# A change to a kernel

A Trainium2 kernel in Tile for eight cores. Each change is traced through the code before it is run; then its result is given, and at the end why.

## The inputs

From the reference program:

~~~python
kernel_name = 'mk_adj_resnorm_d1_adj_r2_7db58c'
_drawn_inputs = setup_float32
def setup_float32(seed: int=0):
    np.random.seed(seed)
    _w = jnp.asarray
    def _rec_inputs():
        import jax
        import jax.numpy as jnp
        _gk = jax.random.key(0)
        x = -0.0004039 + 1 * jax.random.normal(jax.random.fold_in(_gk, 1), (64, 128, 384), jnp.float32)
        _w = (1.0 + jnp.arange(128, dtype=jnp.float32)) ** (-0.5)
        _w = _w / _w.mean()
        _pij = jnp.clip(0.015625 * _w[:, None] * _w[None, :], 0.0, 1.0)
        _a = jax.random.uniform(jax.random.fold_in(_gk, 2), (64, 128, 128)) < _pij
        _af = _a.astype(jnp.float32)
        adj = _af
        return (x, adj)
    x, adj = _rec_inputs()
    def _L0_gnn_setup():
        import jax, jax.numpy as jnp
        import numpy as np
        B, S, H, L = (32, 256, 384, 2)
        def _layer_norm(z, a, b, eps=0.001):
            mu = jnp.mean(z, axis=-1, keepdims=True)
            sigma = jnp.std(z, axis=-1, keepdims=True, ddof=1)
            return (z - mu) / (sigma + eps) * a + b
        key = jax.random.key(0)
        ks = jax.random.split(key, 6)
        hidden_state = jax.random.normal(ks[0], (B, S, H), dtype=jnp.float32)
        adjacency_matrix = (jax.random.uniform(ks[1], (B, S, S)) < 0.2).astype(jnp.float32)
        W_left = 0.05 * jax.random.normal(ks[2], (L, H, H), dtype=jnp.float32)
        W_right = 0.05 * jax.random.normal(ks[3], (L, H, H), dtype=jnp.float32)
        W_lin = 0.05 * jax.random.normal(ks[4], (L, H, H), dtype=jnp.float32)
        b_lin = jnp.zeros((L, H), dtype=jnp.float32)
        ln_a = jnp.ones((L, H), dtype=jnp.float32)
        ln_b = jnp.zeros((L, H), dtype=jnp.float32)
        return {'hidden_state': hidden_state, 'adjacency_matrix': adjacency_matrix, 'W_left': W_left, 'W_right': W_right, 'W_lin': W_lin, 'b_lin': b_lin, 'ln_a': ln_a, 'ln_b': ln_b}
    _L0_gnn_all = _L0_gnn_setup()
    _L0_gnn_in = {k: v for k, v in _L0_gnn_all.items() if k in ('W_left', 'W_right', 'W_lin', 'b_lin', 'ln_a', 'ln_b')}
    del _L0_gnn_all
    return {'x': x, 'adj': adj, 'L0_gnn_W_left': _L0_gnn_in['W_left'], 'L0_gnn_W_right': _L0_gnn_in['W_right'], 'L0_gnn_W_lin': _L0_gnn_in['W_lin'], 'L0_gnn_b_lin': _L0_gnn_in['b_lin'], 'L0_gnn_ln_a': _L0_gnn_in['ln_a'], 'L0_gnn_ln_b': _L0_gnn_in['ln_b']}
def setup_float32(seed=0):
    import zlib
    import numpy as np
    out = dict(_drawn_inputs(seed))
    spreads = {'L0_gnn_b_lin': (0.0, 0.1), 'L0_gnn_ln_a': (1.0, 0.2), 'L0_gnn_ln_b': (0.0, 0.1)}
    factors = {}
    for name, (base, spread) in spreads.items():
        noise = np.random.default_rng([zlib.crc32(name.encode()), seed]).standard_normal(out[name].shape)
        drawn = base * np.exp(spread * noise) if base else spread * noise
        out[name] = jnp.asarray(drawn.astype(out[name].dtype))
    for name, factor in factors.items():
        out[name] = (out[name] * factor).astype(out[name].dtype)
    return out
def setup_inputs():
    return {k: jnp.asarray(v).astype(jnp.bfloat16) for k, v in setup_float32(0).items()}
~~~

## The kernel

This version passes the check below.

~~~python
import math
import concourse.bass as bass
from concourse import mybir
from concourse.libnrt import PhysicalAddress, get_dma_mask_from_physical, logical_to_physical_core_id
F32 = mybir.dt.float32
BF = mybir.dt.bfloat16
ALU = mybir.AluOpType
ACT = mybir.ActivationFunctionType
ENG = mybir.EngineType
H = 384
KC = 3
G = 8
NP = 4
TEMPER = math.sqrt(float(H))
def input_shard_spec():
    ax = ("core_a", "core_b", "hbm")
    return {"x": (ax, None, None), "adj": (ax, None, None)}
def kernel(tc, ins, outs):
    nc = tc.nc
    x, adj, out = ins["x"], ins["adj"], outs[0]
    w_left, w_right, w_lin = ins["L0_gnn_W_left"], ins["L0_gnn_W_right"], ins["L0_gnn_W_lin"]
    b_lin, ln_a, ln_b = ins["L0_gnn_b_lin"], ins["L0_gnn_ln_a"], ins["L0_gnn_ln_b"]
    from contextlib import ExitStack
    with ExitStack() as es:
        const = es.enter_context(tc.tile_pool(name="const", bufs=1))
        work = es.enter_context(tc.tile_pool(name="work", bufs=2))
        psp = es.enter_context(tc.tile_pool(name="psp", bufs=2, space=bass.MemoryType.PSUM))
        psh = es.enter_context(tc.tile_pool(name="psh", bufs=2, space=bass.MemoryType.PSUM))
        psu = es.enter_context(tc.tile_pool(name="psu", bufs=1, space=bass.MemoryType.PSUM))
        psc = es.enter_context(tc.tile_pool(name="psc", bufs=2, space=bass.MemoryType.PSUM))
        pst = es.enter_context(tc.tile_pool(name="pst", bufs=1, space=bass.MemoryType.PSUM))
        wz = const.tile([128, 256], BF, name="wz")
        ident = const.tile([128, 128], BF, name="ident")
        tri = const.tile([128, 128], F32, name="tri")
        ones = const.tile([128, 1], BF, name="ones")
        row1 = const.tile([1, 128], BF, name="row1")
        cm = const.tile([128, 2, 2], F32, name="cm")
        half = const.tile([128, 2, 2], F32, name="half")
        nc.vector.memset(wz[:], 0.0)
        nc.vector.memset(ones[:], 1.0)
        nc.vector.memset(row1[:], 1.0)
        nc.vector.memset(half[:, 0], 0.5)
        nc.vector.memset(half[:, 1], -0.5)
        nc.vector.memset(cm[:, :, 0], -1.0 / (H * math.sqrt(H)))
        nc.vector.memset(cm[:, :, 1], 1.0 / H)
        nc.gpsimd.memset(ident[:], 1.0)
        nc.gpsimd.affine_select(out=ident[:], in_=ident[:], pattern=[[-1, 128]], compare_op=ALU.is_equal,
                                fill=0.0, base=0, channel_multiplier=1)
        nc.gpsimd.memset(tri[:], 1.0)
        nc.gpsimd.affine_select(out=tri[:], in_=tri[:], pattern=[[1, 128]], compare_op=ALU.is_gt,
                                fill=0.0, base=0, channel_multiplier=-1)
        xs = [const.tile([128, 2, H], BF, name=f"x{q}") for q in range(NP)]
        adjs = [const.tile([128, 2, 128], BF, name=f"adj{q}") for q in range(NP)]
        wl = [const.tile([128, KC, H], BF, name=f"wl{l}") for l in range(2)]
        wr = [const.tile([128, KC, H], BF, name=f"wr{l}") for l in range(2)]
        wn = [const.tile([128, KC, H], BF, name=f"wn{l}") for l in range(2)]
        wt = [const.tile([128, KC, H], BF, name=f"wt{l}") for l in range(2)]
        def ld_x(q):
            nc.sync.dma_start(out=xs[q][:], in_=x[2 * q:2 * q + 2].rearrange("g p h -> p g h"))
        def ld_adj(q):
            (nc.scalar if q == 0 else nc.sync).dma_start(out=adjs[q][:], in_=adj[2 * q:2 * q + 2].rearrange("g p h -> p g h"))
        def ld_w(eng, t, w, l):
            eng.dma_start(out=t[l][:], in_=w[l].rearrange("(c p) h -> p c h", p=128))
        ld_x(0)
        ld_w(nc.scalar, wl, w_left, 0)
        ld_w(nc.sync, wr, w_right, 0)
        ld_adj(0)
        ld_w(nc.sync, wn, w_lin, 0)
        ld_x(1)
        bb = const.tile([128, 2, H], BF, name="bb")
        ab1 = const.tile([128, 2, H], BF, name="ab1")
        ab0b = const.tile([128, 2, KC], BF, name="ab0b")
        ab0 = const.tile([128, 2, KC], F32, name="ab0")
        nc.gpsimd.dma_start(out=bb[:], in_=b_lin[:, :].unsqueeze(0).broadcast_to([128, 2, H]))
        ld_adj(1)
        ld_x(2)
        nc.gpsimd.dma_start(out=ab0b[:, 0, :], in_=ln_a[0].rearrange("(c p) -> p c", p=128))
        nc.gpsimd.dma_start(out=ab0b[:, 1, :], in_=ln_b[0].rearrange("(c p) -> p c", p=128))
        ld_adj(2)
        ld_w(nc.sync, wl, w_left, 1)
        ld_w(nc.sync, wr, w_right, 1)
        ld_w(nc.sync, wn, w_lin, 1)
        ld_x(3)
        ld_adj(3)
        nc.gpsimd.dma_start(out=ab1[:, 0, :], in_=ln_a[1:2].broadcast_to([128, H]))
        nc.gpsimd.dma_start(out=ab1[:, 1, :], in_=ln_b[1:2].broadcast_to([128, H]))
        bsum = const.tile([128, 2], F32, name="bsum")
        bbc = const.tile([128, 2, H], BF, name="bbc")
        junk = const.tile([128, H], BF, name="junk")
        def bias(l):
            nc.scalar.activation(out=junk[:], in_=bb[:, l, :], func=ACT.Copy, scale=1.0 / H,
                                 accum_out=bsum[:, l:l + 1])
            nc.vector.tensor_scalar(out=bbc[:, l, :], in0=bb[:, l, :], scalar1=bsum[:, l:l + 1], scalar2=None,
                                    op0=ALU.subtract)
        hT = [[const.tile([128, KC, 256], BF, name=f"hT{l}_{q}") for q in range(NP)] for l in range(2)]
        hl = [[const.tile([128, 2, 386], BF, name=f"hl{l}_{q}") for q in range(NP)] for l in range(2)]
        for l in range(2):
            for q in range(NP):
                nc.gpsimd.memset(hl[l][q][:, :, H:H + 1], 1.0)
        adjT = [const.tile([128, 2, 128], BF, name=f"adjT{q}") for q in range(NP)]
        msel = [const.tile([128, 2, 128], BF, name=f"msel{q}") for q in range(NP)]
        ot = [const.tile([128, H], BF, name=f"o{g}") for g in range(G)]
        stage = [const.tile([128, 7, H], BF, name=f"stage{g}") for g in range(G)]
        def xpose(q, first=False):
            if first:
                for k, (pool, tag) in enumerate([(pst, "pt"), (psu, "u"), (psc, "pc")]):
                    pt = pool.tile([128, 256], BF, name="pt0", tag=tag)
                    for g in range(2):
                        nc.tensor.transpose(pt[:, g * 128:(g + 1) * 128], xs[q][:, g, k * 128:(k + 1) * 128], ident[:])
                    (nc.scalar.copy if k == 1 else nc.vector.tensor_copy)(hT[0][q][:, k], pt[:])
                return
            pt = pst.tile([128, KC, 256], BF, name="pt", tag="pt")
            for k in range(KC):
                for g in range(2):
                    nc.tensor.transpose(pt[:, k, g * 128:(g + 1) * 128], xs[q][:, g, k * 128:(k + 1) * 128], ident[:])
            nc.vector.tensor_copy(hT[0][q][:], pt[:])
        def apose(q, pool, tag):
            pt = pool.tile([128, 2, 128], BF, name="pta", tag=tag)
            for g in range(2):
                nc.tensor.transpose(pt[:, g, :], adjs[q][:, g, :], ident[:])
            nc.vector.tensor_copy(adjT[q][:], pt[:])
            up = work.tile([128, 2, 128], BF, name="up")
            lo = work.tile([128, 2, 128], BF, name="lo")
            nc.gpsimd.affine_select(out=up[:], in_=adjs[q][:], pattern=[[0, 2], [1, 128]], compare_op=ALU.is_gt,
                                    fill=0.0, base=0, channel_multiplier=-1)
            nc.gpsimd.affine_select(out=lo[:], in_=adjT[q][:], pattern=[[0, 2], [-1, 128]], compare_op=ALU.is_ge,
                                    fill=0.0, base=0, channel_multiplier=1)
            nc.gpsimd.tensor_tensor(out=msel[q][:], in0=up[:], in1=lo[:], op=ALU.add)
        wms = {}
        def wmean(l, pool, tag):
            wm = const.tile([128, KC], F32, name=f"wm{l}")
            wms[l] = wm
            pm = pool.tile([128, KC], F32, name="pm", tag=tag)
            for c in range(KC):
                for k in range(KC):
                    nc.tensor.matmul(pm[:, c:c + 1], lhsT=wn[l][:, k, c * 128:(c + 1) * 128], rhs=ones[:],
                                     start=(k == 0), stop=(k == KC - 1))
            nc.scalar.activation(out=wm[:], in_=pm[:], func=ACT.Copy, scale=-1.0 / H)
        def wtr(l, c, pool, tag, act):
            wm = wms[l]
            pt = pool.tile([128, H], BF, name="ptw", tag=tag)
            for k in range(KC):
                nc.tensor.transpose(pt[:, k * 128:(k + 1) * 128], wn[l][:, k, c * 128:(c + 1) * 128], ident[:])
            if act:
                nc.scalar.activation(out=wt[l][:, c, :], in_=pt[:], func=ACT.Identity, bias=wm[:, c:c + 1])
            else:
                nc.vector.tensor_scalar(out=wt[l][:, c, :], in0=pt[:], scalar1=wm[:, c:c + 1], scalar2=None,
                                        op0=ALU.add)
        class Unit:
            def __init__(u, l, gs):
                u.l, u.gs, u.n, u.q, u.o = l, gs, len(gs), gs[0] // 2, gs[0] % 2
                u.cols = slice(u.o * 128, (u.o + u.n) * 128)
                u.gsl = slice(u.o, u.o + u.n)
        def stP(u, first=False, hook0=None, hook=None):
            l, q, n = u.l, u.q, u.n
            u.pT = work.tile([128, KC, n, 2, 128], BF, name=f"pT{n}")
            pps = {}
            order = [(c, si) for c in range(KC) for si in range(2)]
            if first:
                order = [(0, 0), (1, 0), (0, 1), (1, 1), (2, 0), (2, 1)]
            for c, si in order:
                w = (wl, wr)[si]
                if n == 2:
                    if si == 0:
                        if first and c == 2:
                            pps[c] = psc.tile([128, 2, 256], F32, name="pp2", tag="pc")
                        else:
                            pps[c] = psp.tile([128, 2, 256], F32, name="pp")
                    dst = pps[c][:, si, :]
                else:
                    if si == 0 and c != 1:
                        pps[c] = psp.tile([128, 2, 2, 128], F32, name="pp1", tag="pp")
                    dst = pps[c // 2 * 2][:, c % 2, si, :]
                for k in range(KC):
                    nc.tensor.matmul(dst, lhsT=w[l][:, k, c * 128:(c + 1) * 128], rhs=hT[l][q][:, k, u.cols],
                                     start=(k == 0), stop=(k == KC - 1))
                if si == 0:
                    continue
                if n == 2:
                    src = pps[c][:].rearrange("p s (g i) -> p s g i", g=2)
                    d = u.pT[:, c].rearrange("p g s i -> p s g i")
                    if c == 1 and l == 0:
                        nc.vector.tensor_copy(d, src)
                    else:
                        nc.scalar.copy(d, src)
                elif c == 1:
                    nc.scalar.copy(u.pT[:, 0:2, 0], pps[0][:])
                elif c == 2:
                    nc.scalar.copy(u.pT[:, 2, 0], pps[2][:, 0])
                if c == 0 and hook0 is not None:
                    hook0()
                if c == 1 and hook is not None:
                    hook()
        def stH(u, i, act=False):
            l, q, g = u.l, u.q, u.gs[i] % 2
            if i == 0:
                u.ph = {}
            ph = u.ph[i] = psh.tile([128, H], F32, name="ph")
            for k in range(KC):
                nc.tensor.matmul(ph[:], lhsT=hT[l][q][:, k, g * 128:(g + 1) * 128], rhs=wt[l][:, k, :],
                                 start=(k == 0), stop=(k == KC - 1 and not act))
            if act:
                nc.tensor.matmul(ph[:], lhsT=row1[:], rhs=bbc[0:1, l, :], start=False, stop=True)
        def evH(u, i, act=False):
            dst = hl[u.l][u.q][:, u.gs[i] % 2, 0:H]
            if act:
                nc.scalar.copy(dst, u.ph[i][:])
            else:
                nc.vector.tensor_tensor(out=dst, in0=u.ph[i][:], in1=bbc[:, u.l, :], op=ALU.add)
        def stU(u):
            n = u.n
            u.pu = psu.tile([128, n, 2, 128], F32, name=f"pu{n}", tag="u")
            for i, g in enumerate(u.gs):
                g = g % 2
                for k in range(KC):
                    nc.tensor.matmul(u.pu[:, i], lhsT=hT[u.l][u.q][:, k, g * 128:(g + 1) * 128], rhs=u.pT[:, k, i],
                                     start=(k == 0), stop=(k == KC - 1))
        def evU(u):
            n = u.n
            u.ut = work.tile([128, n, 128], F32, name=f"ut{n}")
            nc.vector.copy_predicated(out=u.pu[:, :, 0, :],
                                      mask=tri[:].bitcast(mybir.dt.uint32).unsqueeze(1).broadcast_to([128, n, 128]),
                                      data=u.pu[:, :, 1, :])
            nc.vector.tensor_tensor(out=u.ut[:], in0=u.pu[:, :, 0, :], in1=msel[u.q][:, u.gsl], op=ALU.mult)
        def evX(u):
            u.ex = work.tile([128, u.n, 128], BF, name=f"ex{u.n}")
            nc.scalar.activation(out=u.ex[:], in_=u.ut[:], func=ACT.Exp, scale=1.0 / TEMPER)
        def evE(u):
            u.eT = work.tile([128, u.n, 128], BF, name=f"eT{u.n}")
            nc.vector.tensor_tensor(out=u.eT[:], in0=u.ex[:], in1=adjT[u.q][:, u.gsl], op=ALU.mult)
        def small(name, n, *shape):
            return work.tile([128, n, *shape], F32, name=f"{name}{n}", bufs=4)
        def stC(u):
            n = u.n
            u.sm, u.sg, u.sd, u.rr = (small(x, n) for x in ("sm", "sg", "sd", "rr"))
            u.pcs = []
            for i, g in enumerate(u.gs):
                pc = psc.tile([128, H + 1], F32, name="pc", tag="pc")
                u.pcs.append(pc)
                nc.tensor.matmul(pc[:], lhsT=u.eT[:, i, :], rhs=hl[u.l][u.q][:, g % 2, 0:H + 1], start=True, stop=True)
                jk = work.tile([128, H], BF, name="jk")
                nc.scalar.activation(out=jk[:], in_=pc[:, 0:H], func=ACT.Square, scale=1.0 / math.sqrt(H - 1.0),
                                     accum_out=u.sm[:, i:i + 1])
            nc.gpsimd.tensor_tensor(out=u.sg[:], in0=u.sm[:], in1=half[:, 0, 0:n], op=ALU.pow)
        def rec(u):
            for i in range(u.n):
                nc.vector.tensor_scalar(out=u.sd[:, i:i + 1], in0=u.pcs[i][:, H:H + 1], scalar1=1e-3, scalar2=1e-13,
                                        op0=ALU.mult, op1=ALU.add)
            nc.vector.tensor_tensor(out=u.sd[:], in0=u.sd[:], in1=u.sg[:], op=ALU.add)
            nc.vector.reciprocal(u.rr[:], u.sd[:])
        def zz(u, g):
            z = work.tile([128, H], BF, name=f"z{g}")
            if g == 0:
                u.zs = [z]
                nc.vector.tensor_scalar(out=z[:], in0=u.pcs[g][:, 0:H], scalar1=u.rr[:, g:g + 1], scalar2=None,
                                        op0=ALU.mult)
            else:
                u.zs.append(z)
                nc.scalar.activation(out=z[:], in_=u.pcs[g][:, 0:H], func=ACT.Copy, scale=u.rr[:, g:g + 1])
        def stT(u):
            u.pt = pst.tile([128, KC, 256], BF, name="ptz", tag="pt")
            for k in range(KC):
                for g in range(2):
                    nc.tensor.transpose(u.pt[:, k, g * 128:(g + 1) * 128], u.zs[g][:, k * 128:(k + 1) * 128], ident[:])
        def relu(u):
            for k in range(KC):
                nc.scalar.activation(out=hT[1][u.q][:, k, :], in_=u.pt[:, k, :], func=ACT.Relu,
                                     scale=ab0[:, 0, k:k + 1], bias=ab0[:, 1, k:k + 1])
        def t1_(u, i):
            if i == 0:
                u.t, u.t2, u.y = ([work.tile([128, H], BF, name=f"{x}_{j}") for j in range(u.n)]
                                  for x in ("t1", "t2", "y"))
                u.st, u.vs, u.rs = (small(x, u.n) for x in ("st", "vs", "rs"))
                u.mn = small("mn", u.n, 2)
            nc.vector.scalar_tensor_tensor(out=u.t[i][:], in0=u.pcs[i][:, 0:H], scalar=u.rr[:, i:i + 1],
                                           in1=ab1[:, 0, :], op0=ALU.mult, op1=ALU.mult)
        def t2_(u, i, eng):
            eng.tensor_tensor(out=u.t2[i][:], in0=u.t[i][:], in1=ab1[:, 1, :], op=ALU.add)
        def y_(u):
            for i, g in enumerate(u.gs):
                nc.vector.scalar_tensor_tensor(out=u.y[i][:], in0=u.t2[i][:], scalar=0.0, in1=xs[u.q][:, g % 2, :],
                                               op0=ALU.max, op1=ALU.add, accum_out=u.st[:, i:i + 1])
            nc.vector.tensor_tensor(out=u.mn[:], in0=u.st[:].unsqueeze(2).broadcast_to([128, u.n, 2]),
                                    in1=cm[:, 0:u.n], op=ALU.mult)
        def sq2(u):
            for i in range(u.n):
                jk = work.tile([128, H], BF, name="jk2")
                nc.scalar.activation(out=jk[:], in_=u.y[i][:], func=ACT.Square, scale=1.0 / math.sqrt(H),
                                     bias=u.mn[:, i, 0:1], accum_out=u.vs[:, i:i + 1])
        def rs_(u):
            nc.gpsimd.tensor_scalar(out=u.vs[:], in0=u.vs[:], scalar1=1e-5, scalar2=None, op0=ALU.add)
            nc.gpsimd.tensor_tensor(out=u.rs[:], in0=u.vs[:], in1=half[:, 1, 0:u.n], op=ALU.pow)
        def out_(u):
            for i, g in enumerate(u.gs):
                nc.vector.tensor_scalar(out=ot[g][:], in0=u.y[i][:], scalar1=u.mn[:, i, 1:2], scalar2=u.rs[:, i:i + 1],
                                        op0=ALU.subtract, op1=ALU.mult)
        def send(cc, gi):
            for arm in tc.SwitchCoreId([ENG.Pool, ENG.SP], n=128):
                r = arm.logical % 8
                root = arm.logical - r
                ps, pd = (logical_to_physical_core_id(c, arm.node_id_4, trn_type="TRN2") for c in (arm.logical, root))
                if r == 0:
                    tot = 0
                    if gi == 0:
                        cc.wait_entry_barrier(synchronizes=[])
                    for s in range(1, 8):
                        src = logical_to_physical_core_id(root + s, arm.node_id_4, trn_type="TRN2")
                        tot += get_dma_mask_from_physical(src, ps).bit_count()
                    nc.sync.dma_start(out=out[gi], in_=ot[gi][:])
                    cc.wait_inc(cc.sems[gi], tot, acquire=[stage[gi][:]])
                    nc.sync.dma_start(out=out[8 + gi::8].rearrange("r p h -> p r h"), in_=stage[gi][:])
                else:
                    pa = PhysicalAddress.from_phys(pd, node_id=arm.node_id_4)
                    cc.remote_dma(stage[gi][:, r - 1, :], ot[gi][:], remote_sem=cc.sems[gi], pid=pa.pnc,
                                  routing_id=pa.rid, dma_engine_mask=get_dma_mask_from_physical(ps, pd))
        units = [Unit(l, [2 * q, 2 * q + 1]) for l, q in [(0, 0), (0, 1), (0, 2), (1, 0), (0, 3), (1, 1)]]
        units += [Unit(1, [g]) for g in range(4, 8)]
        with tc.collective(replica_groups=[list(range(8))], shared_outs=[s[:] for s in stage],
                           sems=G) as cc, tc.manual_schedule(
                               engines={ENG.PE, ENG.Activation, ENG.DVE, ENG.Pool, ENG.SP}):
            pw = psh.tile([128, 256], F32, name="pw", tag="ph")
            for _ in range(14):
                nc.tensor.matmul(pw[:], lhsT=wz[:, 0:128], rhs=wz[:], start=True, stop=True)
            u0 = units[0]
            xpose(0, first=True)
            stP(u0, first=True)
            apose(0, psc, "pc")
            xpose(1)
            wmean(0, psh, "ph")
            stU(u0)
            evU(u0)
            apose(1, pst, "pt")
            wtr(0, 0, psh, "ph", True)
            wtr(0, 1, psc, "pc", False)
            wtr(0, 2, psc, "pc", True)
            evX(u0)
            bias(0)
            evE(u0)
            pv = pv2 = None
            for n, cu in enumerate(units):
                l = cu.l
                nx = units[n + 1] if n + 1 < len(units) else None
                hook0 = hook = None
                if pv is not None and pv.l == 0:
                    def hook0():
                        zz(pv, 1)
                if n == 0:
                    def hook():
                        wmean(1, psu, "u")
                        xpose(2)
                elif n == 1:
                    def hook():
                        apose(2, pst, "pt")
                        wtr(1, 2, psu, "u", True)
                elif n == 2:
                    def hook():
                        xpose(3)
                elif n == 3:
                    def hook():
                        apose(3, pst, "pt")
                if nx is not None:
                    stP(nx, hook0=hook0, hook=hook)
                if n == 0:
                    for g in range(2):
                        stH(u0, g)
                        evH(u0, g)
                    wtr(1, 0, pst, "pt", True)
                if pv is not None and pv.l == 1:
                    y_(pv)
                if pv is not None and pv.l == 0:
                    stT(pv)
                stC(cu)
                single = nx is not None and nx.n == 1
                if pv2 is not None and pv2.n == 1:
                    out_(pv2)
                if single:
                    stH(nx, 0, act=True)
                    evH(nx, 0, act=True)
                if pv is not None:
                    if pv.l == 0:
                        relu(pv)
                    else:
                        sq2(pv)
                        rs_(pv)
                elif n == 0:
                    bias(1)
                    nc.vector.tensor_copy(ab0[:], ab0b[:])
                if nx is not None:
                    if not single:
                        stH(nx, 0)
                        evH(nx, 0)
                        if n == 0:
                            wtr(1, 1, pst, "pt", True)
                    stU(nx)
                    evU(nx)
                    evX(nx)
                    if not single:
                        stH(nx, 1)
                rec(cu)
                if l == 0:
                    zz(cu, 0)
                    if nx is not None:
                        evE(nx)
                        evH(nx, 1)
                else:
                    if cu.n == 2:
                        t1_(cu, 0)
                    if nx is not None:
                        evE(nx)
                    t1_(cu, cu.n - 1)
                    if nx is not None and not single:
                        evH(nx, 1)
                    for i in range(cu.n):
                        t2_(cu, i, nc.gpsimd if cu.n == 2 else nc.vector)
                if pv is not None and pv.l == 1 and pv.n == 2:
                    out_(pv)
                    for g in pv.gs:
                        send(cc, g)
                if pv2 is not None and pv2.n == 1:
                    send(cc, pv2.gs[0])
                pv2, pv = pv, cu
            y_(pv)
            sq2(pv)
            out_(pv2)
            send(cc, pv2.gs[0])
            rs_(pv)
            out_(pv)
            send(cc, pv.gs[0])
~~~

## The check

Each version is built for the chip and then run in the instruction-level simulator with its race detector on. The run must end, and the outputs must be finite and agree with the reference within bounds. A version can fail by a data race, a semaphore race, a deadlock, NaN or inf, wrong values, a read of memory that it has not written, or a refusal by the build. The simulator fills memory that was never written with NaN and refuses most reads of bytes that still belong to an earlier tile. Tile gives a tile its slot at its first write; tiles of one tag take their slots in the order in which the code first writes them, while other ready work may be reordered; a deadlock over slots is found when the kernel is built. The race detector takes semaphore waits and drains, with what follows from them, as order. Queue order serves between TensorE's matmuls and transposes, except in the row-tile case below; on another engine it does not order a compute instruction's write after an earlier compute instruction's read, whatever the distance. It also counts as data races, when nothing orders them, two engines on one PSUM bank and 32-partition quadrant, reads included; two matmuls from different row tiles of one tiling mode into one bank and quadrant; and two Pool instructions in which different Q7 cores both read or both write the same 16 partitions, the cores being counted from each operand's start partition. A wait on an engine's compute instruction covers its earlier compute instructions. Most reads of SBUF or PSUM bytes last written under another tensor's name are refused, padding included.

## Change 1, to the kernel above

~~~diff
--- before.py
+++ after.py
@@ -215,12 +215,13 @@
                 for k in range(KC):
                     nc.tensor.matmul(u.pu[:, i], lhsT=hT[u.l][u.q][:, k, g * 128:(g + 1) * 128], rhs=u.pT[:, k, i],
                                      start=(k == 0), stop=(k == KC - 1))
-        def evU(u):
+        def evS(u):
             n = u.n
             u.ut = work.tile([128, n, 128], F32, name=f"ut{n}")
             nc.vector.copy_predicated(out=u.pu[:, :, 0, :],
                                       mask=tri[:].bitcast(mybir.dt.uint32).unsqueeze(1).broadcast_to([128, n, 128]),
                                       data=u.pu[:, :, 1, :])
+        def evU(u):
             nc.vector.tensor_tensor(out=u.ut[:], in0=u.pu[:, :, 0, :], in1=msel[u.q][:, u.gsl], op=ALU.mult)
         def evX(u):
             u.ex = work.tile([128, u.n, 128], BF, name=f"ex{u.n}")
@@ -242,11 +243,13 @@
                 nc.scalar.activation(out=jk[:], in_=pc[:, 0:H], func=ACT.Square, scale=1.0 / math.sqrt(H - 1.0),
                                      accum_out=u.sm[:, i:i + 1])
             nc.gpsimd.tensor_tensor(out=u.sg[:], in0=u.sm[:], in1=half[:, 0, 0:n], op=ALU.pow)
-        def rec(u):
+        def rec_a(u):
             for i in range(u.n):
                 nc.vector.tensor_scalar(out=u.sd[:, i:i + 1], in0=u.pcs[i][:, H:H + 1], scalar1=1e-3, scalar2=1e-13,
                                         op0=ALU.mult, op1=ALU.add)
+        def rec_b(u):
             nc.vector.tensor_tensor(out=u.sd[:], in0=u.sd[:], in1=u.sg[:], op=ALU.add)
+        def rec_c(u):
             nc.vector.reciprocal(u.rr[:], u.sd[:])
         def zz(u, g):
             z = work.tile([128, H], BF, name=f"z{g}")
@@ -268,7 +271,7 @@
                                      scale=ab0[:, 0, k:k + 1], bias=ab0[:, 1, k:k + 1])
         def t1_(u, i):
             if i == 0:
-                u.t, u.t2, u.y = ([work.tile([128, H], BF, name=f"{x}_{j}") for j in range(u.n)]
+                u.t, u.t2, u.y = ([work.tile([128, H], BF, name=f"{x}_{j}", bufs=4) for j in range(u.n)]
                                   for x in ("t1", "t2", "y"))
                 u.st, u.vs, u.rs = (small(x, u.n) for x in ("st", "vs", "rs"))
                 u.mn = small("mn", u.n, 2)
@@ -280,6 +283,7 @@
             for i, g in enumerate(u.gs):
                 nc.vector.scalar_tensor_tensor(out=u.y[i][:], in0=u.t2[i][:], scalar=0.0, in1=xs[u.q][:, g % 2, :],
                                                op0=ALU.max, op1=ALU.add, accum_out=u.st[:, i:i + 1])
+        def mn_(u):
             nc.vector.tensor_tensor(out=u.mn[:], in0=u.st[:].unsqueeze(2).broadcast_to([128, u.n, 2]),
                                     in1=cm[:, 0:u.n], op=ALU.mult)
         def sq2(u):
@@ -313,7 +317,7 @@
                     pa = PhysicalAddress.from_phys(pd, node_id=arm.node_id_4)
                     cc.remote_dma(stage[gi][:, r - 1, :], ot[gi][:], remote_sem=cc.sems[gi], pid=pa.pnc,
                                   routing_id=pa.rid, dma_engine_mask=get_dma_mask_from_physical(ps, pd))
-        units = [Unit(l, [2 * q, 2 * q + 1]) for l, q in [(0, 0), (0, 1), (0, 2), (1, 0), (0, 3), (1, 1)]]
+        units = [Unit(l, [2 * q, 2 * q + 1]) for l, q in [(0, 0), (0, 1), (0, 2), (1, 0), (1, 1), (0, 3)]]
         units += [Unit(1, [g]) for g in range(4, 8)]
         with tc.collective(replica_groups=[list(range(8))], shared_outs=[s[:] for s in stage],
                            sems=G) as cc, tc.manual_schedule(
@@ -328,6 +332,7 @@
             xpose(1)
             wmean(0, psh, "ph")
             stU(u0)
+            evS(u0)
             evU(u0)
             apose(1, pst, "pt")
             wtr(0, 0, psh, "ph", True)
@@ -340,22 +345,23 @@
             for n, cu in enumerate(units):
                 l = cu.l
                 nx = units[n + 1] if n + 1 < len(units) else None
+                single = nx is not None and nx.n == 1
                 hook0 = hook = None
                 if pv is not None and pv.l == 0:
                     def hook0():
                         zz(pv, 1)
                 if n == 0:
                     def hook():
-                        wmean(1, psu, "u")
                         xpose(2)
                 elif n == 1:
                     def hook():
                         apose(2, pst, "pt")
-                        wtr(1, 2, psu, "u", True)
+                        wmean(1, psu, "u")
                 elif n == 2:
                     def hook():
+                        wtr(1, 2, psu, "u", True)
                         xpose(3)
-                elif n == 3:
+                elif n == 4:
                     def hook():
                         apose(3, pst, "pt")
                 if nx is not None:
@@ -364,65 +370,92 @@
                     for g in range(2):
                         stH(u0, g)
                         evH(u0, g)
-                    wtr(1, 0, pst, "pt", True)
-                if pv is not None and pv.l == 1:
+                    stU(nx)
+                if pv is not None and pv.l == 1 and not (single and pv.n == 1):
                     y_(pv)
+                    mn_(pv)
                 if pv is not None and pv.l == 0:
                     stT(pv)
+                if pv is not None and pv.l == 0 and single:
+                    relu(pv)
+                late = pv2 is not None and pv2.l == 1 and pv2.n == 1 and nx is not None
+                if late:
+                    sq2(pv2)
                 stC(cu)
-                single = nx is not None and nx.n == 1
-                if pv2 is not None and pv2.n == 1:
-                    out_(pv2)
+                if late:
+                    rs_(pv2)
                 if single:
                     stH(nx, 0, act=True)
                     evH(nx, 0, act=True)
-                if pv is not None:
-                    if pv.l == 0:
+                elif nx is not None:
+                    stH(nx, 0)
+                    evH(nx, 0)
+                if pv is not None and nx is not None:
+                    if pv.l == 0 and not single:
                         relu(pv)
-                    else:
+                    elif pv.l == 1 and pv.n == 2:
                         sq2(pv)
                         rs_(pv)
+                if nx is not None:
+                    if n != 0:
+                        stU(nx)
+                    evS(nx)
+                    rec_a(cu)
+                    evU(nx)
+                    evX(nx)
+                    rec_b(cu)
+                    if not single:
+                        stH(nx, 1)
+                        evH(nx, 1)
+                    elif pv is not None and pv.l == 1 and pv.n == 1:
+                        y_(pv)
+                    rec_c(cu)
+                    if l == 0:
+                        zz(cu, 0)
+                        evE(nx)
+                    else:
+                        if cu.n == 2:
+                            t1_(cu, 0)
+                        evE(nx)
+                        t1_(cu, cu.n - 1)
+                        for i in range(cu.n):
+                            t2_(cu, i, nc.gpsimd)
+                    if single and pv is not None and pv.l == 1 and pv.n == 1:
+                        mn_(pv)
+                    if pv is not None and pv.l == 1 and pv.n == 2:
+                        out_(pv)
+                        for g in pv.gs:
+                            send(cc, g)
+                    if late:
+                        out_(pv2)
+                        for g in pv2.gs:
+                            send(cc, g)
+                if n == 1:
+                    wtr(1, 0, pst, "pt", True)
+                    wtr(1, 1, psu, "u", False)
+                    bias(1)
                 elif n == 0:
-                    bias(1)
                     nc.vector.tensor_copy(ab0[:], ab0b[:])
                 if nx is not None:
-                    if not single:
-                        stH(nx, 0)
-                        evH(nx, 0)
-                        if n == 0:
-                            wtr(1, 1, pst, "pt", True)
-                    stU(nx)
-                    evU(nx)
-                    evX(nx)
-                    if not single:
-                        stH(nx, 1)
-                rec(cu)
-                if l == 0:
-                    zz(cu, 0)
-                    if nx is not None:
-                        evE(nx)
-                        evH(nx, 1)
-                else:
-                    if cu.n == 2:
-                        t1_(cu, 0)
-                    if nx is not None:
-                        evE(nx)
-                    t1_(cu, cu.n - 1)
-                    if nx is not None and not single:
-                        evH(nx, 1)
-                    for i in range(cu.n):
-                        t2_(cu, i, nc.gpsimd if cu.n == 2 else nc.vector)
-                if pv is not None and pv.l == 1 and pv.n == 2:
-                    out_(pv)
-                    for g in pv.gs:
-                        send(cc, g)
-                if pv2 is not None and pv2.n == 1:
-                    send(cc, pv2.gs[0])
-                pv2, pv = pv, cu
+                    pv2, pv = pv, cu
             y_(pv)
-            sq2(pv)
+            mn_(pv)
+            rec_a(cu)
+            rec_b(cu)
+            rec_c(cu)
+            t1_(cu, 0)
+            t2_(cu, 0, nc.vector)
+            y_(cu)
+            sq2(pv2)
+            rs_(pv2)
             out_(pv2)
             send(cc, pv2.gs[0])
+            mn_(cu)
+            sq2(pv)
             rs_(pv)
             out_(pv)
             send(cc, pv.gs[0])
+            sq2(cu)
+            rs_(cu)
+            out_(cu)
+            send(cc, cu.gs[0])
~~~

### Trace

1. Hunks in order:
   - `evU` splits into `evS` (allocates `ut`, `copy_predicated` on `pu`, tag "u") and `evU` (multiply into `ut`).
   - `rec` splits into `rec_a`, `rec_b`, `rec_c` (`sd`, `sg`, `rr`, reads `pcs`).
   - `t1`, `t2` and `y` tiles get `bufs=4`.
   - `mn_` leaves `y_`.
   - The units are reordered: u0=(0,0), u1=(0,1), u2=(0,2), u3=(1,0), u4=(1,1), u5=(0,3), u6..u9 = graphs 4..7.
   - The prologue adds `evS(u0)`.
   - Hooks move `wmean(1)`, `wtr(1,2)` and `apose(3)`.
   - The loop body moves `stU`, `relu`, `sq2`, `rs_`, `evH`, `y_`, `out_`, `send`, `wtr(1,0)`, `wtr(1,1)` and `bias(1)`. `t2_` goes to Pool for single units.
   - The tail is rewritten; the shift `pv2, pv = pv, cu` is skipped when `nx` is None.

2. `evS`/`evU`. `ut` is requested in `evS` but first written by `evU`, so its slot is taken there. Every `evU` has an `evS` before it: prologue u0, then `evS(nx)` and `evU(nx)` in the same trip. `rec_a(cu)` between them touches `pcs` and `sd`, neither of them `pu`. The value multiplied is still the predicated one.

3. `rec` parts. `sg` is written by Pool in `stC`; `rec_b` reads it later in the same trip. For n=0..8 all three parts run inside `if nx is not None`. For n=9 the tail runs `rec_a(cu)`, `rec_b(cu)`, `rec_c(cu)` before `t1_(cu, 0)`. No `rr` is read unwritten.

4. Does the new unit order read `hT[1]` before `relu` writes it?
   - u3 needs `hT[1][0]`: `relu(u0)` runs at n=1, `stP(u3)` at n=2.
   - u4 needs `hT[1][1]`: `relu(u1)` at n=2, `stP(u4)` at n=3.
   - u6 and u7 need `hT[1][2]`: `relu(u2)` at n=3, used from n=5.
   - u8 and u9 need `hT[1][3]`: `relu(u5)` at n=6 through the `single` branch, `stP(u8)` at n=7.
   
   Each writer precedes its reader, and the two `relu` branches exclude one another by `single`.

5. Layer-0 inputs of u5. `xpose(3)` is in the n=2 hook and `stP(u5)` is at n=4. `apose(3)` is in the n=4 hook inside that `stP`; `evU(u5)` reads `msel[3]` and `evE(u5)` reads `adjT[3]` afterwards. For u2, `xpose(2)` is at n=0 and `apose(2)` at n=1, ahead of `evU(u2)`.

6. Layer-1 weights. `wmean(1)` (n=1 hook) sets `wms[1]`. `wtr(1,0)`, `wtr(1,1)` and `bias(1)` end trip 1; `wtr(1,2)` is in the n=2 hook. The first reader is `stH(u3, 0)` at n=2, after `stP(u3)` has called its hook at c=1. `evH(u3)` reads `bbc[:,1]`, written at n=1. `ab0` is copied at the end of n=0 and `relu(u0)` comes at n=1.

7. Can tag "u" (one slot) deadlock? n=0: `stU(u1)` needs u0's `pu` released; `evU(u0)` is in the prologue. `evS(u1)` and `evU(u1)` finish within n=0. n=1: `wmean` tile with its ScalarE read, then `stU(u2)`, `evU(u2)`, then `wtr(1,1)` with its VectorE read. n=2: `wtr(1,2)` and its read, then `stU(u3)`. Later trips have one `pu` each. Every last read precedes the next first write in the issued order.

8. Tag "pt" (one slot). n=0: `xpose(2)`. n=1: `apose(2)`, `stT(u0)`, `relu(u0)`, `wtr(1,0)`. n=2: `xpose(3)`, `stT(u1)`, `relu(u1)`. n=3: `stT(u2)`, `relu(u2)`. n=4: `apose(3)`. n=6: `stT(u5)`, `relu(u5)`. Each tile is consumed before the next one is written.

9. Tag "pc" (two slots). A pair from `stC(cu)` is last read by `t1_(cu,1)` in the same trip or by `zz(cu,1)` in the next `hook0`, which runs inside `stP` before the next `stC`. u5's second half is read by `hook0` in `stP(u7)`; with n=1 units the hook is still reached at c=0, si=1. u9's tile is read in the tail, with no later tile of the tag. Tag "ph": `stH` and `evH` alternate, so at most one is open between them; the two slots are enough.

10. Work tiles. `y_0` is first written in the order u3, u4, u6, u7, u8, u9: four slots, so u8 needs u3's released (last read by `out_(u3)` at n=4) and u9 needs u4's (`out_(u4)` at n=5). `t1_0` and `t2_0` follow suit. Single-unit `small` tiles number four. Six new tiles' growth is 3 names × 2 tags × 2 extra × 768 = 9,216 bytes. `stage` at 43,008 and the weights at 18,432 dominate the constants, which come to roughly 112 KB; the work pool leaves the sum far from the ≈208 KiB that the Trainium skill gives as usable.

11. Single-unit tails by trip.
    - n=7: pv=u6, first `y_` skipped, `y_(u6)` in the `elif`, `mn_(u6)` later; `late` is false because pv2=u5 has l=0.
    - n=8: `late` for u6 runs `sq2`, `rs_`, `out_`, `send`; `y_(u7)` and `mn_(u7)` run.
    - n=9: `single` is false, so `y_(u8)` and `mn_(u8)` run in the loop; `late` is false.
    
    After the loop pv2=u7, pv=u8, cu=u9.

12. Question: the tail's `y_(pv)`, `mn_(pv)` repeat u8. Does `st` double? `st` receives no memset anywhere, so an accumulator adding to old contents would already have met NaN in the unchanged operation; the output overwrites. The inputs `t2`, `xs` and `cm` are unchanged, and nothing reads `mn` between the two, so identical values are rewritten. The rewrite is VectorE on VectorE with Tile tracking the dependency. Redundant, but harmless.

13. Rest of the tail: u9 gets `t1_`, `t2_`, `y_`, `mn_`, `sq2`, `rs_`, `out_`, each after its producer; u7 gets `sq2(pv2)` after its n=8 `mn_`; u8 likewise.

14. Sends. Graphs 0 and 1 go at n=4, 2 and 3 at n=5, 4 at n=8, then 5, 6 and 7 in the tail: each once, ascending, with `gi == 0` still first for `wait_entry_barrier`. Each follows its `out_`. The collective's internals are left out; the send code itself is untouched.

15. Pool legality: `t2_` on Pool for singles reads and writes SBUF bf16 only; the skill's bar on GpSimd and PSUM is not met. All operands start at partition 0, so core ownership agrees. `y_` on VectorE reads `t2` a trip later under a tracked dependency.

16. Weighing: no moved read precedes its writer, and no slot wait points forward. The riskiest new access is the repeated `y_(u8)`, closed by unchanged inputs and an overwriting accumulator output. Next is `stU(u1)` moved early on the single "u" slot, closed by `evU(u0)` in the prologue. The forecast is a pass, with residual doubt about the unseen collective code.

Verdict before the run: it passes the check (chance of passing: 88 in 100).

### Result

The version passed the check.

## Why change 1 passed

A near version deadlocked:

~~~text
concourse.bass_interp.DeadlockException: Deadlock detected!
Tile y_0_2293 (needed by I-2300, InstTensorScalarPtr from kernel.py::284) is waiting for a slot of tag 'y_0' (without tag= or offset=, a tile's tag is its name) of pool 'work' (bufs=2); all of that tag's slots are held by y_0_2038, y_0_2105.
If the tiles on a line above must be live at the same time, raise bufs= for their tag or give some of them another tag.
Core 0, ins I-2305, InstTensorScalarPtr from kernel.py::299 deadlocked waiting for instruction I-2300, InstTensorScalarPtr from kernel.py::284 to start in instruction I-2305
[cut]
~~~

From that version to this one:

~~~diff
--- before.py
+++ after.py
@@ -272,5 +272,5 @@
         def t1_(u, i):
             if i == 0:
-                u.t, u.t2, u.y = ([work.tile([128, H], BF, name=f"{x}_{j}") for j in range(u.n)]
+                u.t, u.t2, u.y = ([work.tile([128, H], BF, name=f"{x}_{j}", bufs=4) for j in range(u.n)]
                                   for x in ("t1", "t2", "y"))
                 u.st, u.vs, u.rs = (small(x, u.n) for x in ("st", "vs", "rs"))
@@ -379,8 +379,9 @@
                 if pv is not None and pv.l == 0 and single:
                     relu(pv)
-                if pv2 is not None and pv2.l == 1 and single:
+                late = pv2 is not None and pv2.l == 1 and pv2.n == 1 and nx is not None
+                if late:
                     sq2(pv2)
                 stC(cu)
-                if pv2 is not None and pv2.l == 1 and single:
+                if late:
                     rs_(pv2)
                 if single:
@@ -390,8 +391,8 @@
                     stH(nx, 0)
                     evH(nx, 0)
-                if pv is not None and not single and nx is not None:
-                    if pv.l == 0:
+                if pv is not None and nx is not None:
+                    if pv.l == 0 and not single:
                         relu(pv)
-                    else:
+                    elif pv.l == 1 and pv.n == 2:
                         sq2(pv)
                         rs_(pv)
@@ -422,9 +423,9 @@
                     if single and pv is not None and pv.l == 1 and pv.n == 1:
                         mn_(pv)
-                    if pv is not None and pv.l == 1 and not single:
+                    if pv is not None and pv.l == 1 and pv.n == 2:
                         out_(pv)
                         for g in pv.gs:
                             send(cc, g)
-                    if pv2 is not None and pv2.l == 1 and single:
+                    if late:
                         out_(pv2)
                         for g in pv2.gs:
@@ -434,4 +435,5 @@
                     wtr(1, 1, psu, "u", False)
                     bias(1)
+                elif n == 0:
                     nc.vector.tensor_copy(ab0[:], ab0b[:])
                 if nx is not None:
~~~

The riskiest place is the tail. There `y_(cu)` for u9 is issued before `out_(pv2)` for u7 and `out_(pv)` for u8. `y_0` tiles are first written in the order u3, u4, u6, u7, u8, u9.

With `bufs=4`, u8 can take the slot u3 held and u9 the one u4 held. Their last reads are `out_(u3)` at n=4 and `out_(u4)` at n=5, both earlier than the tail on VectorE, so neither write waits on a later instruction.

The near version had the pool's two slots, as its message says: `bufs=2`, "held by y_0_2038, y_0_2105". Lines 284 and 299 of its code are in `y_` and `out_`. In the code's order only u9's first write of `y_0`, in the tail, comes while both earlier tiles still await their `out_`, so the two holders are u7's and u8's tiles and `y_0_2293` is u9's. The write in I-2300 needs u7's slot, which only `out_(u7)` frees, and that stands behind it on VectorE under `tc.manual_schedule`. The message reports the later TensorScalarPtr, I-2305, waiting for I-2300 to start. The line that differs and prevents this is `bufs=4` in `t1_`.

The deciding rule is the stated one, that a tile takes its slot at its first write, in code order within its tag, together with this: the slot comes back only after the old tile's last access, here the read in `out_`. The message confirms it. The deadlock was found at build, so that version never came to its run.

On a chip. No chip run of this version is shown, and a pass in the simulator leaves that open.

The trace in hindsight. The forecast was right. Step 10 decided it: six `y_0` tiles on four slots, u8 after `out_(u3)` at n=4 and u9 after `out_(u4)` at n=5; the recount agrees. It did not say that with two slots `y_(u9)` would sit ahead of `out_(u7)` on VectorE, and step 16 names the repeated `y_(u8)` as the riskiest access instead of this one.

One slip, step 10: "Six new tiles' growth". Six tags gain two slots each, so 12 slots; 12 × 768 = 9,216 bytes stands.

Step 12 infers from the missing memset that the accumulator output overwrites; the pass agrees with that. Step 14 rests on left-out collective code, and the pass settles that doubt for the simulator only.

To carry over. When a software-pipelined tail is reordered so that a later unit's tile is first written before earlier units' last reads on the same in-order engine, count the tiles of that tag live at that write against its `bufs`.
